# A change to a kernel

A Trainium2 kernel in raw Bass. Each change is traced through the code before it is run; then its result is given, and at the end why.

## The inputs

From the reference program:

~~~python
kernel_name = 'mk_conv_attn_hybrid_d2_conv_nchw256_r2_6672eb'
~~~

The reference program's inputs, by name, type and shape:

~~~text
x: float32 [8, 128, 32, 32]
L0_conv_Wq: float32 [64, 128]
L0_conv_bq: float32 [64]
L0_conv_Wk: float32 [64, 128]
L0_conv_bk: float32 [64]
L0_conv_Wv: float32 [64, 128]
L0_conv_bv: float32 [64]
L0_conv_Wo: float32 [128, 64]
L0_conv_bo: float32 [128]
L1_attn_W_in: float32 [584, 128]
L1_attn_conv_w: float32 [320, 4]
L1_attn_conv_b: float32 [320]
L1_attn_dt_bias: float32 [8]
L1_attn_A_log: float32 [8]
L1_attn_Dp: float32 [8]
L1_attn_gnorm_w: float32 [256]
L1_attn_norm_w: float32 [128]
L1_attn_W_out: float32 [128, 256]
L1_ffn_router_w: float32 [8, 128]
L1_ffn_w1: float32 [8, 128, 128]
L1_ffn_b1: float32 [8, 128]
L1_ffn_w2: float32 [8, 128, 128]
L1_ffn_b2: float32 [8, 128]
~~~

## The kernel

This version passes the check below. Parts that the changes do not touch are left out, as marked.

~~~python
from contextlib import ExitStack
import concourse.bass as bass
from concourse import mybir
ALU = mybir.AluOpType
ACT = mybir.ActivationFunctionType
F32 = mybir.dt.float32
F32R = mybir.dt.float32r
AX_X = mybir.AxisListType.X
# ... lines 9 to 15 stand in the diff
    B, C, N = x.shape
    DK = bqk.shape[0] // 2
    DV = wv.shape[1]
    NT = N // P
    GN_EPS = 1e-5
    R = N // DV
# ... lines 22 to 24 left out
    HD = DI // NH
# ... lines 26 to 32 stand in the diff
    EXPERT_STEPS = 18
    with ExitStack() as ctx:
        def sb(name, shape, dt=F32):
            return ctx.enter_context(nc.sbuf_tensor(name, shape, dt))
        def sem(name):
# ... lines 38 to 48 stand in the diff
        gm = sb("gm", [P, B, 2])
        gvar = sb("gvar", [P, B])
# ... lines 51 to 67 left out
        ones_f = sb("ones_f", [P, P])
# ... lines 69 to 72 left out
        def asb(name, shape, dt=F32):
            return A.enter_context(nc.sbuf_tensor(name, shape, dt))
        def msb(name, shape, dt=F32):
            return M.enter_context(nc.sbuf_tensor(name, shape, dt))
# ... lines 77 to 89 stand in the diff
        o_t = asb("o_t", [P, N])
        o_n = asb("o_n", [P, NT, DV])
# ... lines 92 to 95 left out
        gmean = asb("gmean", [P, P])
        w_qk = asb("w_qk", [P, 2 * DK])
# ... lines 98 to 116 stand in the diff
        dta = msb("dta", [P, NT * NH])
# ... lines 118 to 127 left out
        for u in range(2):
            xs.append(msb(f"xs{u}", [P, NT, DI]))
            zs.append(msb(f"zs{u}", [P, 2, N]))
# ... lines 131 to 137 stand in the diff
        eo = [msb(f"eo{u}", [P, NT * NH]) for u in range(2)]
# ... lines 139 to 147 left out
        srs = msb("srs", [P, NT])
# ... lines 149 to 195 left out
        picture_loaded = sem("picture_loaded")
# ... lines 197 to 217 left out
        pv_product = sem("pv_product")
        o_parts_copied = sem("o_parts_copied")
        o_folded = sem("o_folded")
# ... lines 221 to 226 stand in the diff
        e_weights_split = sem("e_weights_split")
# ... lines 228 to 247 left out
        e_sum_turned = sem("e_sum_turned")
# ... lines 249 to 257 stand in the diff
        m_residual_ready = sem("m_residual_ready")
        m_normed_turned = sem("m_normed_turned")
        m_xh_ready = sem("m_xh_ready")
        m_xl_ready = sem("m_xl_ready")
# ... lines 262 to 274 left out
        m_inner_ready = sem("m_inner_ready")
# ... lines 276 to 294 left out
        m_x_updated = sem("m_x_updated")
        m_dve_step = sem("m_dve_step")
        m_rstd_ready = sem("m_rstd_ready")
        m_gated_ready = sem("m_gated_ready")
        m_squares_summed = sem("m_squares_summed")
# ... lines 300 to 307 left out
        T = ps[:, 4:6, :]
        O = ps[:, 6:8, :]
        lo_banks, hi_banks = ps[:, 0:2, :], ps[:, 2:4, :]
# ... lines 311 to 324 left out
        def by_picture(b, banks):
            return O if isinstance(b, int) and b == 0 else banks
        def attended(engine, body):
            body(0, 0, True, False)
            with engine.Fori(0, B // 2 - 1) as i:
                for odd in range(2):
                    body(2 * i + (1 + odd), 1 - odd, False, False)
            body(B - 1, 1, False, True)
        @block.sync
# ... lines 334 to 340 stand in the diff
                    sp.wait_ge(picture_loaded, 16 * (b + 1))
# ... lines 342 to 397 left out
            with sp.Fori(0, B // 2) as i:
                for u in range(2):
# ... lines 400 to 403 left out
                    sp.sem_inc(out_free, 1)
        @block.gpsimd
        def _(pool):
            nc.gpsimd.memset(decf[:], 0.0)
            nc.gpsimd.memset(neg_one[:], -1.0)
            nc.gpsimd.memset(neg_half[:], -0.5).then_inc(consts_set, 1)
            pool.wait_ge(consts_set, 1)
            for n, (b0, b1) in enumerate(stat_groups):
# ... lines 412 to 428 stand in the diff
                    pool.wait_ge(m_x_gathered, 3 * b + 2)
                if c >= 2 or not isinstance(b, int) or b > 0:
                    pool.wait_ge(m_y_product, NT * b + c - 1)
                nc.gpsimd.tensor_tensor(heads(xdt[c % 2][:]), heads(xs[u][:, c, :]), per_head(dts[u][:, c, :]),
                                        ALU.mult).then_inc(m_xdt_ready, 1)
            def decayed(b, u):
                pool.wait_ge(m_row_factors_spread, 64 * (b + 1))
                pool.sem_inc(wait_carrier, 1)
# ... lines 437 to 449 left out
            def weighted(b, u):
# ... lines 451 to 454 left out
                for c0, c1 in ((0, 4), (4, NT - 1)):
                    nc.gpsimd.tensor_tensor(
                        xw[:, c0:c1, :].rearrange("p c (h d) -> p (c h) d", h=NH),
                        xs[u][:, c0:c1, :].rearrange("p c (h d) -> p (c h) d", h=NH),
                        wend[u][:, c0:c1, :].rearrange("p c (h o) -> p (c h) o", o=1).to_broadcast([P, (c1 - c0) * NH, HD]),
                        ALU.mult).then_inc(m_xw_ready, 1)
# ... lines 461 to 472 stand in the diff
                    if c + 1 < NT:
# ... lines 474 to 490 left out
            def start_sum(b, u):
# ... lines 492 to 494 left out
                nc.gpsimd.tensor_tensor(acc[u][:].rearrange("p t c -> p (t c)"), X[:, b, :],
                                        un[:].rearrange("p t c -> p (t c)"), ALU.add).then_inc(e_sum_started, 1)
            def experts(b, u, first, last):
# ... lines 498 to 505 stand in the diff
            scanned(pool, scan)
# ... lines 507 to 509 left out
        def _(pe):
# ... lines 511 to 515 left out
            def scores(b, u, j, start=False):
# ... lines 517 to 525 left out
                for h in range(2):
                    last = nc.tensor.matmul(S[j % 2][:, h, :], q_b[u][:, j * P:(j + 1) * P],
                                            k_a[u][:, h * BANK:(h + 1) * BANK], start=False, stop=True)
                last.then_inc(scores_ready, 1)
# ... lines 530 to 536 stand in the diff
            def values(b):
# ... lines 538 to 551 left out
            def pv(b, u, h, quarter):
                if quarter == 0:
                    pe.wait_ge(pt_left_ready, NT * b + 4 * (h + 1))
                    pe.wait_ge(pt_right_ready, NT * b + 4 * (h + 1))
                    if h == 0 and not (isinstance(b, int) and b == B - 1):
                        pe.wait_ge(v_ready, b + 2)
# ... lines 558 to 564 stand in the diff
            def fold_parts(b):
# ... lines 566 to 569 left out
# ... lines 570 to 584 stand in the diff
                        if late_pv[quarter] == slot:
# ... lines 586 to 598 left out
            def attend(b, u, first, last):
                for j in range(NT):
                    if j + 2 < NT:
                        scores(b, u, j + 2)
                    elif not last:
                        scores(b + 1, 1 - u, j + 2 - NT)
                    beside(b, u, first, last, j)
                    turn(b, j, start=first)
# ... lines 607 to 616 stand in the diff
                        pe.wait_ge(var_ready, 3)
            def cols(banks, t, w):
                q = BANK // w
                return banks[:, t // q, (t % q) * w:(t % q + 1) * w]
# ... lines 621 to 624 left out
            def group(b, u, g, h):
# ... lines 626 to 631 stand in the diff
                        pe.wait_ge(m_conv_ready, 3 * b + 1)
                r = slice(h * BANK, (h + 1) * BANK)
                last = split((hi_banks, lo_banks, hi_banks)[g][:, h, :], (w_xh[:, g, :], w_xl[:, g, :]),
# ... lines 635 to 660 stand in the diff
                    nc.tensor.matmul(o, xh[:, r], w_dt[:].rearrange("p k h -> p (k h)"), start=True, stop=False)
                    last = nc.tensor.matmul(o, xl[:, r], w_dt[:].rearrange("p k h -> p (k h)"), start=False, stop=True)
                last.then_inc(m_z_product, 1)
            def gates(b, u, g, h):
# ... lines 665 to 676 left out
            def turn_x(b, u, g):
# ... lines 678 to 766 left out
            def scan(b, u, first, last):
                for c in range(NT):
                    if c == 0:
                        decay(b, u, 0, first)
                        if not first:
                            pe.wait_ge(m_gated_ready, NT * b)
# ... lines 773 to 780 stand in the diff
# ... lines 781 to 785 left out
                    if c >= 2 or not first:
                        pe.wait_ge(m_gated_ready, NT * b + c - 1)
# ... lines 788 to 797 left out
                    elif c == 4:
                        pe.wait_ge(e_weights_split, 1)
                        pe.wait_ge(m_x_updated, B - 1)
                        logits(0, 0)
                    elif c == 6:
# ... lines 803 to 812 stand in the diff
                    if at == slot:
                        part(b, u, *of)
# ... lines 815 to 899 left out
            pe.wait_ge(m_xl_ready, 1)
# ... lines 901 to 912 stand in the diff
            pe.wait_ge(m_gated_ready, NT * B)
# ... lines 914 to 922 left out
        def _(act):
# ... lines 924 to 927 left out
            def k_high(b, u):
                nc.scalar.activation(k_a[u][0:DK].rearrange("p (a n) -> p a n", a=2), O[DK:2 * DK],
                                     ACT.Identity, bias=b_qk[DK:2 * DK, 0:1]).then_inc(qk_high_ready, 1)
            def exponentials(b, u, j, start=False):
# ... lines 932 to 934 left out
                nc.scalar.activation(probs[:, j % 2, :].rearrange("p (a n) -> p a n", a=2), S[j % 2], ACT.Exp,
# ... lines 936 to 942 stand in the diff
                act.wait_ge(pv_product, 2 * b + 2)
                nc.scalar.activation(o_t[:].rearrange("p (a n) -> p a n", a=2), O, ACT.Copy).then_inc(o_parts_copied, 1)
# ... lines 945 to 951 left out
            def attend(b, u, first, last):
                for j in range(NT):
                    if j + 1 < NT:
                        exponentials(b, u, j + 1, start=first)
# ... lines 956 to 970 stand in the diff
                    if j == NT - 1 and last:
# ... lines 972 to 999 stand in the diff
                nc.scalar.activation(two(cacc[u][:, g, :]), banks, ACT.Identity, bias=cb[:, g:g + 1],
                                     scale=cw[:, g, DCONV - 1:DCONV]).then_inc(m_tap_ready, 1)
            def steps(b, u):
                act.wait_ge(m_z_product, 3 * b + 1)
                nc.scalar.activation(dtp[:].rearrange("p t k h -> p (t k h)"), lo_banks[:, 0, 0:2 * NT * NH],
                                     ACT.Copy).then_inc(m_dt_copied, 1)
            def silus(b, u):
# ... lines 1007 to 1015 left out
            def softplus(b, u):
# ... lines 1017 to 1032 left out
            def gather_b(b, u):
# ... lines 1034 to 1045 left out
                                     ACT.Exp).then_inc(m_decay_ready, 1)
# ... lines 1047 to 1054 stand in the diff
                    if not last:
# ... lines 1056 to 1064 stand in the diff
                    if not last:
# ... lines 1066 to 1068 left out
                    elif c == 3:
# ... lines 1070 to 1079 stand in the diff
                        part(b, u, *of)
            def token_norm(b):
# ... lines 1082 to 1085 left out
                for t in range(NT):
                    last = nc.scalar.activation(un[:, t, :], X[:, b, t * P:(t + 1) * P], ACT.Identity,
                                                bias=enb[:, t:t + 1], scale=ers[:, t:t + 1])
# ... lines 1089 to 1124 left out
            k_high(0, 0)
            exponentials(0, 0, 0, start=True)
            attended(act, attend)
            copy_o(B - 1)
            for part, of, _ in act_parts[4:]:
                part(0, 0, *of)
            act.wait_ge(attention_done, 1)
            scanned(act, scan)
            square(B - 1, NT - 1)
            act.wait_ge(m_x_updated, B)
# ... lines 1135 to 1139 left out
        def _(dve):
# ... lines 1141 to 1147 stand in the diff
            own = [0]
            def link(ins):
                own[0] += 1
                ins.then_inc(dve_linked, 1)
# ... lines 1152 to 1165 left out
            def prepare_mamba():
# ... lines 1167 to 1183 left out
                link(nc.vector.tensor_scalar(a_neg[:], a_neg[:], -1.0, None, ALU.mult))
# ... lines 1185 to 1191 stand in the diff
                nc.vector.scalar_tensor_tensor(q_a[u][DK:2 * DK].rearrange("p (a n) -> p a n", a=2), O[0:DK],
                                               b_qk[0:DK, 0:1],
                                               q_a[u][0:DK].bitcast(F32).rearrange("p (a n) -> p a n", a=2),
                                               ALU.add, ALU.subtract).then_inc(qk_low_ready, 1)
# ... lines 1196 to 1201 left out
            def v_parts(b, u):
                dve.wait_ge(v_product, b + 1)
                v_bias = b_v[:].rearrange("p (o v) -> p o v", o=1).to_broadcast([P, NT, DV])
                nc.vector.tensor_tensor(v_f[u][:], O[:, 0, :].rearrange("p (k v) -> p k v", v=DV), v_bias,
                                        ALU.add).then_inc(v_ready, 1)
            def maximum(b, j):
                dve.wait_ge(scores_ready, NT * b + j + 1)
# ... lines 1209 to 1215 stand in the diff
                nc.vector.reciprocal(rinv[:], rsum[u][:]).then_inc(sum_inverse_ready, 1)
                dve.wait_ge(sum_inverse_ready, b + 1)
                dve.wait_ge(o_folded, b + 1)
                nc.vector.tensor_tensor(o_n[:], O[:, 0, :].rearrange("p (k v) -> p k v", v=DV),
                                        rinv[:].rearrange("p (k o) -> p k o", o=1).to_broadcast([P, NT, DV]),
# ... lines 1221 to 1238 stand in the diff
                    if slot == q_low_at:
# ... lines 1240 to 1244 left out
            def attend(b, u, first, last):
                for j in range(NT):
                    if j + 2 < NT:
                        maximum(b, j + 2)
# ... lines 1249 to 1256 stand in the diff
                        own[0] += 1
                        dve.wait_ge(dve_linked, own[0])
                        moments(1)
                    if j == 1 and first:
                        variances(1)
                    if first and 1 <= j < B - 1:
                        aggregated = statistics(j + 1)
                    if first and j == NT - 1:
                        link(aggregated)
                        moments(2)
                        variances(2)
                    if j < NT - 1:
# ... lines 1269 to 1278 stand in the diff
                return t.rearrange("p (h d) -> p h d", h=NH)
            def per_head(t, d=HD):
                return t.rearrange("p (h o) -> p h o", o=1).to_broadcast([t.shape[0], NH, d])
            def tile(t, banks=lo_banks):
                return banks[:, t // 4, (t % 4) * P:(t % 4 + 1) * P]
            def front(b, u):
# ... lines 1285 to 1287 left out
                def step(ins):
# ... lines 1289 to 1310 stand in the diff
                    banks = (hi_banks, lo_banks, hi_banks)[g][0:rows].rearrange("p a n -> p (a n)")
                    if k == 1:
                        dve.wait_ge(m_tap_ready, 3 * b + g + 1)
                    ins = nc.vector.scalar_tensor_tensor(cacc[u][0:rows, g, k:N], banks[:, 0:N - k],
# ... lines 1315 to 1320 left out
                def steps():
                    dve.wait_ge(m_dt_copied, b + 1)
                    step(nc.vector.tensor_tensor(dtr[:], dtp[:, :, 0, :], dtp[:, :, 1, :], ALU.add))
                    step(nc.vector.tensor_tensor(dtr[:], dtr[:],
                                                 dtb[:].rearrange("p (o h) -> p o h", o=1).to_broadcast([P, NT, NH]),
                                                 ALU.add))
                    nc.vector.scalar_tensor_tensor(dta[:], xf, -1.0, xf, ALU.mult,
                                                   ALU.max).then_inc(m_exponent_ready, 1)
                def softplus(half):
# ... lines 1330 to 1342 left out
                def exponents():
# ... lines 1344 to 1352 left out
                def ends():
                    dve.wait_ge(m_factors_ready, b + 1)
                    nc.vector.tensor_tensor(wend[u][:].rearrange("p c h -> p (c h)"), eo[u][:], df,
                                            ALU.mult).then_inc(m_wend_ready, 1)
                def inner():
                    assert n[0] == DVE_FRONT_STEPS, n
                    dve.wait_ge(m_inner_product, b + 1)
                    nc.vector.tensor_tensor(g_sb[u][:], hi_banks.rearrange("p a (t s) -> p (a t) s", s=P),
# ... lines 1361 to 1371 stand in the diff
                                               g_sb[u][:, c:c + 1, :].to_broadcast([P, NH, P]),
                                               ALU.min, ALU.mult).then_inc(m_mix_ready, 1)
            def states(b):
                dve.wait_ge(m_increments_product, b + 1)
                dve.wait_ge(m_decf_ready, 2 * b + 2)
                nc.vector.tensor_tensor_scan(state[:].rearrange("p g d c -> p (g d c)"),
                                             decf[:].rearrange("p g d c -> p (g d c)"),
                                             ps[:, 7, 0:2 * DS * (NT - 1)], 0.0, ALU.mult,
                                             ALU.add).then_inc(m_state_ready, 1)
            def mean_square(b):
                dve.wait_ge(m_squares_summed, b + 1)
                nc.vector.tensor_scalar(sve[:].rearrange("p (k a) -> p a k", a=2), ps[:, 6:8, DI:DI + NT // 2], 1.0 / DI, GN2_EPS, ALU.mult,
                                        ALU.add).then_inc(m_square_mean_ready, 1)
# ... lines 1385 to 1393 stand in the diff
                    if at == slot:
                        part(*of)
            def scan(b, u, first, last):
                if not last:
                    parts = front(b + 1, 1 - u)
                else:
                    statistics, low, largest, places, softmax, weights, turned, biases = scores(0, 0)
# ... lines 1401 to 1441 left out
                def step(ins):
                    n[0] += 1
                    ins.then_inc(e_dve_step, 1)
                    dve.wait_ge(e_dve_step, EXPERT_STEPS * b + n[0])
                def statistics():
                    for t in range(NT):
                        last = nc.vector.bn_stats(est[:, t, :], X[:, b, t * P:(t + 1) * P])
                    step(last)
                    dve.sem_inc(wait_carrier, 1)
                    for t in range(NT):
                        last = nc.vector.bn_aggr(emv[:, t, :], est[:, t, :])
                    step(last)
                    nc.vector.tensor_scalar(eve[:], emv[:, :, 1], LN_EPS, None, ALU.add).then_inc(e_var_ready, 1)
# ... lines 1455 to 1520 left out
            first_parts = front(0, 0)
# ... lines 1522 to 1533 left out
            attended(dve, attend)
# ... lines 1535 to 1547 stand in the diff
def kernel(**inputs):
    import numpy as np
    import concourse.bacc as bacc
    from concourse.bass_utils import run_bass_kernel_spmd as run
# ... lines 1552 to 1563 stand in the diff
    }
# ... lines 1565 to 1604 left out
    for name in _INS:
        v = np.ascontiguousarray(a[name])
        arrays[f"in_{name}"] = v
        args.append(nc.dram_tensor(f"in_{name}", v.shape, mybir.dt.from_np(v.dtype), kind="ExternalInput").ap())
# ... lines 1609 to 1612 left out
~~~

## The check

Each version is built for the chip and then run in the instruction-level simulator with its race detector on. The run must end, and the outputs must be finite and agree with the reference within bounds. A version can fail by a data race, a semaphore race, a deadlock, NaN or inf, wrong values, a read of memory that it has not written, or a refusal by the build. The simulator fills memory that was never written with NaN and refuses most reads of bytes that still belong to an earlier tile.

## Change 1, to the kernel above

~~~diff
--- before.py
+++ after.py
@@ -9,7 +9,7 @@
 AX_XY = mybir.AxisListType.XY
 P = 128
 BANK = 512
-def hybrid_kernel(nc, x, wqk, bqk, wv, bv_rows, wo2, bo, ident, fold, group_mean,
+def hybrid_kernel(nc, x, x_tok, wqk, bqk, wv, bv_rows, wo2, bo, ident, fold, group_mean,
                   wz, wx, norm_w, conv_w, conv_b, dt_bias, a_log, d_skip, wout, gnorm_w,
                   tri, ones, sel_rows, head_rows,
                   router, w1, b1, w2, b2_blocks, iota8, out):
@@ -26,7 +26,7 @@
     DS = 32
     DCONV = conv_w.shape[2]
     LN_EPS = 1e-5
-    DVE_FRONT_STEPS = 18
+    DVE_FRONT_STEPS = 15
     F32_EPS = 2.0 ** -23
     GN2_EPS = 1e-5
     NE = w1.shape[1]
@@ -38,11 +38,17 @@
             return ctx.enter_context(nc.semaphore(name))
         ps = ctx.enter_context(nc.psum_tensor("ps", [P, 8, BANK], F32))
         b_qk = sb("b_qk", [P, 1])
-        b_o = sb("b_o", [P, 1])
         id_f = sb("id_f", [P, P])
         neg_half = sb("neg_half", [P, 2 * NT])
         neg_one = sb("neg_one", [P, NT])
         X = sb("X", [P, B, N])
+        bst = sb("bst", [P, NT, 6])
+        bmv = sb("bmv", [P, NT, 2])
+        bve = sb("bve", [P, 2, NT])
+        nmean = sb("nmean", [P, NT])
+        rs = sb("rs", [P, B, 2, NT])
+        rp1 = sb("rp1", [P, B, NT])
+        rnb = sb("rnb", [P, B, 2, NT])
         gst = sb("gst", [P, B, 2, 6])
         gmv = sb("gmv", [P, B, 2])
         gE = sb("gE", [P, B, 2])
@@ -77,13 +83,13 @@
         q_a, q_b, k_a = [asb("q_a0", [P, N], F32R)], [asb("q_b0", [P, N], F32R)], [asb("k_a0", [P, N], F32R)]
         xn = asb("xn", [P, N])
         v_f = [asb("v_f0", [P, NT, DV])]
-        pt = [asb("pt0", [P, NT, N])]
+        pt = asb("pt", [P, NT, N])
         q_a.append(asb("q_a1", [P, N], F32R))
         q_b.append(asb("q_b1", [P, N], F32R))
         k_a.append(asb("k_a1", [P, N], F32R))
         v_f.append(asb("v_f1", [P, NT, DV]))
         probs = asb("probs", [P, 2, N])
-        pt.append(asb("pt1", [P, NT, N]))
+        xc = asb("xc", [P, B, N])
         nmax = asb("nmax", [P, NT])
         rsum = [asb(f"rsum{u}", [P, NT]) for u in range(2)]
         rinv = asb("rinv", [P, NT])
@@ -98,19 +104,11 @@
         w_v = asb("w_v", [P, DV])
         b_v = asb("b_v", [P, DV])
         w_o = asb("w_o", [P, P])
+        b_o = asb("b_o", [P, P])
         A.close()
-        xc = msb("xc", [P, N])
         xt = msb("xt", [P, NT, P])
         xh = msb("xh", [P, N], F32R)
         xl = msb("xl", [P, N], F32R)
-        bst = msb("bst", [P, NT, 6])
-        bmv = msb("bmv", [P, NT, 2])
-        bve = msb("bve", [P, 2, NT])
-        nmean = msb("nmean", [P, NT])
-        rs = msb("rs", [P, 2, NT])
-        rp1 = msb("rp1", [P, NT])
-        rnb = msb("rnb", [P, 2, NT])
-        res = [msb("res0", [P, NT, P])]
         cacc = [msb("cacc0", [P, 3, N])]
         dtp = msb("dtp", [P, NT, 2, NH])
         dtr = msb("dtr", [P, NT, NH])
@@ -131,7 +129,6 @@
             c_dec.append(msb(f"c_dec{u}", [P, NT, 2, P]))
             b_tok.append(msb(f"b_tok{u}", [P, NT, DS]))
             g_sb.append(msb(f"g_sb{u}", [P, NT, P]))
-        res.append(msb("res1", [P, NT, P]))
         cacc.append(msb("cacc1", [P, 3, N]))
         dts = [msb(f"dts{u}", [P, NT, NH]) for u in range(2)]
         wend = [msb(f"wend{u}", [P, NT, NH]) for u in range(2)]
@@ -221,6 +218,9 @@
         o_normed = sem("o_normed")
         wo_product = sem("wo_product")
         x_updated = sem("x_updated")
+        tokens_loaded = [sem("first_tokens_loaded"), sem("other_tokens_loaded")]
+        x_biased = sem("x_biased")
+        m_moments_step = sem("m_moments_step")
         out_stored = sem("out_stored")
         out_free = sem("out_free")
         e_weights_loaded = sem("e_weights_loaded")
@@ -249,9 +249,7 @@
         e_out_ready = sem("e_out_ready")
         e_dve_step = sem("e_dve_step")
         e_weights_high = sem("e_weights_high")
-        m_x_copied = sem("m_x_copied")
         m_rows_written = sem("m_rows_written")
-        m_tokens_turned = sem("m_tokens_turned")
         m_var_ready = sem("m_var_ready")
         m_scales_ready = sem("m_scales_ready")
         m_normed = sem("m_normed")
@@ -334,7 +332,7 @@
         def _(sp):
             def load_pictures(b0, b1):
                 for b in range(b0, b1):
-                    sp.dma_start(X[:, b, :], x[b]).then_inc(picture_loaded, 16)
+                    sp.dma_start(xc[:, b, :], x[b]).then_inc(picture_loaded, 16)
                     if b == 0:
                         for dst, src in loads[:9]:
                             sp.dma_start(dst[:], src).then_inc(attn_weights_loaded, 16)
@@ -412,17 +410,25 @@
                 pool.wait_ge(var_ready, n + 1)
                 nc.gpsimd.tensor_tensor(grs[:, b0:b1], gvar[:, b0:b1], neg_half[:, b0:b1],
                                         ALU.pow).then_inc(rstd_ready, 1)
+            for b in range(B):
+                if b == 0:
+                    pool.wait_ge(tokens_loaded[0], 16 * 2)
+                elif b == 2:
+                    pool.wait_ge(tokens_loaded[1], 16 * (B - 2))
+                xb = X[:, b, :].rearrange("p (t c) -> p t c", c=P)
+                nc.gpsimd.tensor_tensor(xb, xb, b_o[:].rearrange("p (o c) -> p o c", o=1).to_broadcast([P, NT, P]),
+                                        ALU.add).then_inc(x_biased, 1)
             def heads(t):
                 return t.rearrange("p (h d) -> p h d", h=NH)
             def per_head(t):
                 return t.rearrange("p (h o) -> p h o", o=1).to_broadcast([t.shape[0], NH, HD])
-            def norms(b, u):
+            def norms(b):
                 pool.wait_ge(m_var_ready, b + 1)
-                nc.gpsimd.tensor_tensor(rs[:], bve[:], neg_half[:, 0:2 * NT].rearrange("p (n t) -> p n t", n=2),
+                nc.gpsimd.tensor_tensor(rs[:, b], bve[:], neg_half[:, 0:2 * NT].rearrange("p (n t) -> p n t", n=2),
                                         ALU.pow).then_inc(m_rstd_ready, 1)
                 pool.wait_ge(m_rstd_ready, b + 1)
-                nc.gpsimd.tensor_tensor(rp1[:], rs[:, 0, :], ones_f[:, 0:NT], ALU.add)
-                nc.gpsimd.tensor_tensor(rnb[:], rs[:], nmean[:].rearrange("p (o t) -> p o t", o=1).to_broadcast([P, 2, NT]),
+                nc.gpsimd.tensor_tensor(rp1[:, b], rs[:, b, 0, :], ones_f[:, 0:NT], ALU.add)
+                nc.gpsimd.tensor_tensor(rnb[:, b], rs[:, b], nmean[:].rearrange("p (o t) -> p o t", o=1).to_broadcast([P, 2, NT]),
                                         ALU.mult).then_inc(m_scales_ready, 1)
             def operand(b, u, c):
                 if c == 0:
@@ -461,12 +467,13 @@
             def root(b):
                 pool.wait_ge(m_square_mean_ready, b + 1)
                 nc.gpsimd.tensor_tensor(srs[:], sve[:], neg_half[:, 0:NT], ALU.pow).then_inc(m_rms_ready, 1)
-            root_at, norms_at = 0, 0.5
+            root_at = 0
+            def attend(b, u, first, last):
+                if not first:
+                    norms(b - 1)
             def beside(b, u, first, last, slot):
                 if slot == root_at and not first:
                     root(b - 1)
-                if slot == norms_at and not last:
-                    norms(b + 1, 1 - u)
             def scan(b, u, first, last):
                 for c in range(NT):
                     beside(b, u, first, last, c)
@@ -498,8 +505,8 @@
                 if not last:
                     norm(b + 1, 1 - u)
                     start_sum(b + 1, 1 - u)
-            norms(0, 0)
-            pool.wait_ge(x_updated, 2 * B)
+            attended(pool, attend)
+            norms(B - 1)
             decayed(0, 0)
             operand(0, 0, 0)
             weighted(0, 0)
@@ -530,7 +537,7 @@
             def projections(b):
                 pe.wait_ge(xn_ready, b + 1)
                 if not isinstance(b, int) or b > 1:
-                    pe.wait_ge(x_updated, 2 * (b - 1))
+                    pe.wait_ge(x_updated, b - 1)
                 for h in range(2):
                     last = nc.tensor.matmul(O[:, h, :], w_qk[:], xn[:, h * BANK:(h + 1) * BANK], start=True, stop=True)
                 last.then_inc(qk_product, 1)
@@ -558,7 +565,7 @@
                 for e in range(2):
                     k = 2 * quarter + e
                     last = nc.tensor.matmul(O[e * DV:(e + 1) * DV, h, :], v_f[u][:, k, :],
-                                            pt[u][:, k, h * BANK:(h + 1) * BANK],
+                                            pt[:, k, h * BANK:(h + 1) * BANK],
                                             start=(quarter == 0), stop=(quarter == 3), tile_position=(0, e * DV))
                 if quarter == 3:
                     last.then_inc(pv_product, 1)
@@ -570,15 +577,17 @@
                 last.then_inc(o_folded, 1)
             def out_projection(b):
                 pe.wait_ge(o_normed, b + 1)
-                for e in range(2):
-                    r = slice(64 * e, 64 * e + 64)
-                    last = nc.tensor.matmul(O[:, 1 - e, :], w_o[r, :], o_n[r].rearrange("p j v -> p (j v)"),
-                                            start=True, stop=True)
+                pe.sem_inc(wait_carrier, 1)
+                for j in range(NT):
+                    for e in range(2):
+                        r = slice(64 * e, 64 * e + 64)
+                        last = nc.tensor.matmul(O[r, j // 4, j % 4 * P:(j % 4 + 1) * P], o_n[r, j, :], w_o[r, :],
+                                                start=True, stop=True, tile_position=(64 * e, 64 * e))
                 last.then_inc(wo_product, 1)
             late_pv = [0.5, 0.5, 1, 1]
             fold_at, out_at = 1.5, 2.5
-            projections_at, values_at = 3, 5
-            early_pv = [6, 6.5, 7, 7.5]
+            projections_at, values_at = 3, 5.5
+            early_pv = [6.5, 7, 7, 7.5]
             def beside(b, u, first, last, slot):
                 if not first:
                     for quarter in range(4):
@@ -607,10 +616,8 @@
                     beside(b, u, first, last, j + 0.5)
                     if j == 1 and first:
                         group_means(1)
-                    if j == 3 and last:
-                        pe.wait_ge(x_updated, 2 * b)
-                        turn_in(0)
                     if j == 6 and last:
+                        pe.wait_ge(x_updated, b)
                         turn_normed(0, 0)
                     if j == 7 and first:
                         group_means(2)
@@ -626,6 +633,8 @@
                 if h == 0:
                     if g == 0:
                         pe.wait_ge(m_xl_ready, b + 1)
+                        if not isinstance(b, int) or b > 1:
+                            pe.wait_ge(m_x_updated, b - 1)
                     elif g == 1:
                         pe.wait_ge(m_dt_copied, b + 1)
                     else:
@@ -635,26 +644,15 @@
                              (xh[:, r], xl[:, r]))
                 if h == 1:
                     last.then_inc(m_group_product, 1)
-            def turn_in(b):
-                pe.wait_ge(m_x_copied, b + 1)
+            def turn_normed(b, u):
+                pe.wait_ge(m_normed, b + 1)
                 if not isinstance(b, int) or b > 0:
                     pe.wait_ge(m_x_gathered, 3 * b)
                 for t in range(NT):
-                    last = nc.tensor.transpose(cols(by_picture(b, lo_banks), t, P), xc[:, t * P:(t + 1) * P], id_f[:])
-                last.then_inc(m_tokens_turned, 1)
-            def turn_normed(b, u):
-                pe.wait_ge(m_normed, b + 1)
-                if isinstance(b, int) and b == 0:
-                    pe.wait_ge(m_residual_ready, 1)
-                else:
-                    pe.wait_ge(m_inner_ready, b)
-                if not isinstance(b, int) or b > 1:
-                    pe.wait_ge(m_x_updated, b - 1)
-                for t in range(NT):
-                    last = nc.tensor.transpose(cols(by_picture(b, hi_banks), t, P), xt[:, t, :], id_f[:])
+                    last = nc.tensor.transpose(cols(by_picture(b, lo_banks), t, P), xt[:, t, :], id_f[:])
                 last.then_inc(m_normed_turned, 1)
             def steps(b, u):
-                pe.wait_ge(m_residual_ready, b + 1)
+                pe.wait_ge(m_xl_ready, b + 1)
                 for t in range(NT):
                     r = slice(t * P, (t + 1) * P)
                     o = lo_banks[:, 0, 2 * t * NH:2 * (t + 1) * NH]
@@ -773,8 +771,6 @@
                             sum_of_squares(b - 1, NT - 2)
                             sum_of_squares(b - 1, NT - 1)
                             out_product(b - 1)
-                        if not last:
-                            turn_in(b + 1)
                     if not last:
                         pieces(b + 1, 1 - u, c - 0.25)
                     if c + 1 < NT:
@@ -803,10 +799,10 @@
                         turn_weights(0, 0)
                     elif c == 7:
                         second_biases(0)
-            pe_parts = [(turn_normed, (), 1.5), (group, (0, 0), 3), (group, (0, 1), 3), (steps, (), 3),
-                        (group, (1, 0), 3.5), (group, (1, 1), 3.5), (group, (2, 0), 4.5),
-                        (group, (2, 1), 4.5), (cumulate, (), 5), (gates, (0, 0), 6), (gates, (0, 1), 6),
-                        (gates, (1, 0), 6), (gates, (1, 1), 6), (turn_x, (0,), 6), (turn_x, (1,), 6),
+            pe_parts = [(turn_normed, (), 0.5), (steps, (), 1.5), (group, (0, 0), 1.5), (group, (0, 1), 1.5),
+                        (group, (1, 0), 2), (group, (1, 1), 2), (group, (2, 0), 3.5),
+                        (group, (2, 1), 3.5), (cumulate, (), 4.5), (gates, (0, 0), 5), (gates, (0, 1), 5),
+                        (gates, (1, 0), 5.5), (gates, (1, 1), 5.5), (turn_x, (0,), 6), (turn_x, (1,), 6.5),
                         (turn_b, (), 6.75), (inner_products, (), 7.5)]
             def pieces(b, u, slot):
                 for part, of, at in pe_parts:
@@ -901,12 +897,14 @@
             for h in range(2):
                 for quarter in range(4):
                     pv(B - 1, 1, h, quarter)
+            steps(0, 0)
             for h in range(2):
                 group(0, 0, 0, h)
             fold_parts(B - 1)
-            steps(0, 0)
+            for h in range(2):
+                group(0, 0, 1, h)
             out_projection(B - 1)
-            for part, of, _ in pe_parts[4:]:
+            for part, of, _ in pe_parts[6:]:
                 part(0, 0, *of)
             pe.wait_ge(attention_done, 1)
             scanned(pe, scan)
@@ -936,7 +934,7 @@
                                      bias=nmax[:, j:j + 1], accum_out=rsum[u][:, j:j + 1]).then_inc(probs_ready, 1)
             def left_turned(b, u, j):
                 act.wait_ge(probs_turned, 2 * (NT * b + j) + 1)
-                nc.scalar.activation(pt[u][:, 0:4, j * P:(j + 1) * P], T[:, 0, :].rearrange("p (k n) -> p k n", n=P),
+                nc.scalar.activation(pt[:, 0:4, j * P:(j + 1) * P], T[:, 0, :].rearrange("p (k n) -> p k n", n=P),
                                      ACT.Copy).then_inc(pt_left_ready, 1)
             o_copy_at, q_high_at, k_high_at = 1, 3.5, 4
             def copy_o(b):
@@ -956,15 +954,16 @@
                     elif not last:
                         exponentials(b + 1, 1 - u, 0)
                     beside(b, u, first, last, j)
-                    if not first and j == 0:
-                        act.wait_ge(pv_product, 2 * b - 1)
+                    if not first and j in (0, 4):
+                        act.wait_ge(pv_product, 2 * b - 1 + j // 4)
                     left_turned(b, u, j)
+                    if first and j in (2, 6):
+                        for k in range(2) if j == 2 else range(2, B):
+                            nc.scalar.dma_start(X[:, k, :], x_tok[k]).then_inc(tokens_loaded[j // 4], 16)
                     beside(b, u, first, last, j + 0.5)
                     if j == 0 and last:
                         act.wait_ge(mamba_weights_loaded, 16 * (len(loads) - 9 + 2))
                         nc.scalar.activation(a_neg[:], a_neg[:], ACT.Exp).then_inc(a_exp_ready, 1)
-                    if j == 2 and last:
-                        fetch(0, 0)
                     if j == 5 and last:
                         normed(0, 0)
                         shortcut(0, 0)
@@ -972,28 +971,24 @@
                         high(0, 0)
             def two(t):
                 return t.rearrange("p (a n) -> p a n", a=2)
-            def fetch(b, u):
-                if not isinstance(b, int) or b > 0:
-                    act.wait_ge(m_tokens_turned, b)
-                nc.scalar.activation(xc[:], X[:, b, :], ACT.Copy).then_inc(m_x_copied, 1)
             def normed(b, u):
                 act.wait_ge(m_scales_ready, b + 1)
+                if not isinstance(b, int) or b > 0:
+                    act.wait_ge(m_normed_turned, b)
                 for t in range(NT):
-                    last = nc.scalar.activation(xt[:, t, :], by_picture(b, lo_banks)[:, t // 4, (t % 4) * P:(t % 4 + 1) * P],
-                                                ACT.Identity, bias=rnb[:, 1, t:t + 1], scale=rs[:, 1, t:t + 1])
+                    last = nc.scalar.activation(xt[:, t, :], X[:, b, t * P:(t + 1) * P], ACT.Identity,
+                                                bias=rnb[:, b, 1, t:t + 1], scale=rs[:, b, 1, t:t + 1])
                 last.then_inc(m_normed, 1)
             def shortcut(b, u):
                 act.wait_ge(m_normed, b + 1)
-                if not isinstance(b, int) or b > 1:
-                    act.wait_ge(m_x_updated, b - 1)
-                    act.wait_ge(m_gated_ready, NT * (b - 1))
                 for t in range(NT):
-                    last = nc.scalar.activation(res[u][:, t, :], by_picture(b, lo_banks)[:, t // 4, (t % 4) * P:(t % 4 + 1) * P],
-                                                ACT.Identity, bias=rnb[:, 0, t:t + 1], scale=rp1[:, t:t + 1])
+                    xb = X[:, b, t * P:(t + 1) * P]
+                    last = nc.scalar.activation(xb, xb, ACT.Identity, bias=rnb[:, b, 0, t:t + 1],
+                                                scale=rp1[:, b, t:t + 1])
                 last.then_inc(m_residual_ready, 1)
             def high(b, u):
                 act.wait_ge(m_normed_turned, b + 1)
-                nc.scalar.activation(two(xh[:]), by_picture(b, hi_banks), ACT.Copy).then_inc(m_xh_ready, 1)
+                nc.scalar.activation(two(xh[:]), by_picture(b, lo_banks), ACT.Copy).then_inc(m_xh_ready, 1)
             def tap(b, u, g):
                 banks = (hi_banks, lo_banks, hi_banks)[g]
                 act.wait_ge(m_group_product, 3 * b + g + 1)
@@ -1047,8 +1042,6 @@
             def scan(b, u, first, last):
                 for c in range(NT):
                     if c == 0:
-                        if not last:
-                            pieces(b + 1, 1 - u, c)
                         if not first:
                             square(b - 1, NT - 1)
                         decays(b, 0, first)
@@ -1056,9 +1049,7 @@
                         pieces(b + 1, 1 - u, c - 0.25)
                     if c + 1 < NT:
                         decays(b, c + 1, first)
-                    if c == 1 and not first:
-                        act.wait_ge(m_squares_summed, b)
-                    if c >= 1 and not last:
+                    if not last:
                         pieces(b + 1, 1 - u, c)
                     if c >= 1:
                         square(b, c - 1)
@@ -1070,10 +1061,9 @@
                         token_high(0, 0)
                     elif c == 5:
                         gate_exponentials(0)
-            act_parts = [(fetch, (), 0), (normed, (), 1.5), (high, (), 2), (shortcut, (), 2.5),
-                         (steps, (), 3), (tap, (0,), 3), (softplus, (), 4.75), (tap, (1,), 4.75),
-                         (factors, (), 5), (tap, (2,), 5), (silus, (), 6), (gather_x, (), 7),
-                         (gather_b, (), 7.5)]
+            act_parts = [(normed, (), -0.25), (high, (), 1), (shortcut, (), 3), (steps, (), 1.5), (tap, (0,), 2),
+                         (softplus, (), 2), (tap, (1,), 2.5), (tap, (2,), 3.5), (factors, (), 4.75),
+                         (silus, (), 5.5), (gather_x, (), 6.5), (gather_b, (), 7)]
             def pieces(b, u, slot):
                 for part, of, at in act_parts:
                     if at == slot:
@@ -1141,7 +1131,7 @@
             def statistics(b):
                 dve.wait_ge(picture_loaded, 16 * (b + 1))
                 for h in range(2):
-                    last = nc.vector.bn_stats(gst[:, b, h, :], X[:, b, h * BANK:(h + 1) * BANK])
+                    last = nc.vector.bn_stats(gst[:, b, h, :], xc[:, b, h * BANK:(h + 1) * BANK])
                 last.then_inc(bn_halves_ready, 1)
                 dve.wait_ge(bn_halves_ready, b + 1)
                 return nc.vector.bn_aggr(gmv[:, b, :], gst[:, b, :, :].rearrange("p h s -> p (h s)"))
@@ -1185,7 +1175,7 @@
             def normalize(b, n):
                 dve.wait_ge(rstd_ready, n + 1)
                 nc.vector.tensor_scalar(xn[:].rearrange("p (r c) -> p r c", r=R),
-                                        X[:, b, :].rearrange("p (c r) -> p r c", r=R), gm[:, b, 0:1],
+                                        xc[:, b, :].rearrange("p (c r) -> p r c", r=R), gm[:, b, 0:1],
                                         grs[:, bass.ds(b, 1)], ALU.subtract, ALU.mult).then_inc(xn_ready, 1)
             def q_low(b, u):
                 dve.wait_ge(qk_high_ready, 2 * b + 1)
@@ -1209,7 +1199,7 @@
                 nc.vector.tensor_reduce(nmax[:, j:j + 1], S[j % 2], AX_XY, ALU.max, negate=True).then_inc(max_ready, 1)
             def right_turned(b, u, j):
                 dve.wait_ge(probs_turned, 2 * (NT * b + j) + 2)
-                nc.vector.tensor_copy(pt[u][:, 4:8, j * P:(j + 1) * P],
+                nc.vector.tensor_copy(pt[:, 4:8, j * P:(j + 1) * P],
                                       T[:, 1, :].rearrange("p (k n) -> p k n", n=P)).then_inc(pt_right_ready, 1)
             def divide(b, u):
                 dve.wait_ge(probs_ready, NT * b + NT)
@@ -1221,18 +1211,37 @@
                                         ALU.mult).then_inc(o_normed, 1)
             def residual(b):
                 dve.wait_ge(wo_product, b + 1)
-                for e in range(2):
-                    xe = X[:, b, :].rearrange("p (j e v) -> p e j v", e=2, v=DV)[:, e]
-                    nc.vector.scalar_tensor_tensor(xe, O[:, 1 - e, :].rearrange("p (j v) -> p j v", v=DV),
-                                                   b_o[:, 0:1], xe, ALU.add, ALU.add).then_inc(x_updated, 1)
-            divide_at, residual_at = 1.5, 2.5
-            normalize_at, q_low_at, k_low_at, v_at = 1.5, 4, 4.5, 5.5
+                dve.wait_ge(x_biased, b + 1)
+                xb = X[:, b, :].rearrange("p (a n) -> p a n", a=2)
+                nc.vector.tensor_tensor(xb, O, xb, ALU.add).then_inc(x_updated, 1)
+            def token_moments(b):
+                def step(ins, k):
+                    ins.then_inc(m_moments_step, 1)
+                    dve.wait_ge(m_moments_step, 3 * b + k)
+                dve.wait_ge(x_updated, b + 1)
+                for t in range(NT):
+                    last = nc.vector.bn_stats(bst[:, t, :], X[:, b, t * P:(t + 1) * P])
+                step(last, 1)
+                dve.sem_inc(wait_carrier, 1)
+                for t in range(NT):
+                    last = nc.vector.bn_aggr(bmv[:, t, :], bst[:, t, :])
+                step(last, 2)
+                if not isinstance(b, int) or b > 0:
+                    dve.wait_ge(m_scales_ready, b)
+                nc.vector.tensor_scalar(nmean[:], bmv[:, :, 0], -1.0, None, ALU.mult)
+                step(nc.vector.tensor_scalar(bve[:, 0, :], bmv[:, :, 1], LN_EPS, None, ALU.add), 3)
+                nc.vector.scalar_tensor_tensor(bve[:, 1, :], bve[:, 0, :], F32_EPS, bmv[:, :, 1],
+                                               ALU.mult, ALU.add).then_inc(m_var_ready, 1)
+            divide_at, residual_at, moments_at = 1.5, 2.5, 3.5
+            normalize_at, q_low_at, k_low_at, v_at = 1.5, 4, 4.5, 6
             def beside(b, u, first, last, slot):
                 if not first:
                     if slot == divide_at:
                         divide(b - 1, 1 - u)
                     if slot == residual_at:
                         residual(b - 1)
+                    if slot == moments_at:
+                        token_moments(b - 1)
                 if not last:
                     if slot == normalize_at:
                         normalize(b + 1, 1 if first else 2)
@@ -1249,8 +1258,8 @@
                     elif not last:
                         maximum(b + 1, j + 2 - NT)
                     beside(b, u, first, last, j)
-                    if not first and j == 0:
-                        dve.wait_ge(pv_product, 2 * b - 1)
+                    if not first and j in (0, 4):
+                        dve.wait_ge(pv_product, 2 * b - 1 + j // 4)
                     right_turned(b, u, j)
                     if j == 0 and first:
                         statistics(1).then_inc(dve_linked, 1)
@@ -1269,10 +1278,8 @@
                         beside(b, u, first, last, j + 0.5)
                     if j == 3 and last:
                         prepare_mamba()
-                    if j == 4 and last:
+                    if j == NT - 1 and last:
                         first_parts[0][0]()
-                    if j == NT - 1 and last:
-                        first_parts[1][0]()
             def two(t):
                 return t.rearrange("p (a n) -> p a n", a=2)
             def heads(t):
@@ -1289,22 +1296,9 @@
                     n[0] += 1
                     ins.then_inc(m_dve_step, 1)
                     dve.wait_ge(m_dve_step, DVE_FRONT_STEPS * b + n[0])
-                def statistics():
-                    dve.wait_ge(m_tokens_turned, b + 1)
-                    for t in range(NT):
-                        last = nc.vector.bn_stats(bst[:, t, :], tile(t, by_picture(b, lo_banks)))
-                    step(last)
-                    dve.sem_inc(wait_carrier, 1)
-                    for t in range(NT):
-                        last = nc.vector.bn_aggr(bmv[:, t, :], bst[:, t, :])
-                    step(last)
-                    nc.vector.tensor_scalar(nmean[:], bmv[:, :, 0], -1.0, None, ALU.mult)
-                    step(nc.vector.tensor_scalar(bve[:, 0, :], bmv[:, :, 1], LN_EPS, None, ALU.add))
-                    nc.vector.scalar_tensor_tensor(bve[:, 1, :], bve[:, 0, :], F32_EPS, bmv[:, :, 1],
-                                                   ALU.mult, ALU.add).then_inc(m_var_ready, 1)
                 def low():
                     dve.wait_ge(m_xh_ready, b + 1)
-                    nc.vector.tensor_tensor(two(xl[:]), by_picture(b, hi_banks), two(xh[:].bitcast(F32)),
+                    nc.vector.tensor_tensor(two(xl[:]), by_picture(b, lo_banks), two(xh[:].bitcast(F32)),
                                             ALU.subtract).then_inc(m_xl_ready, 1)
                 def conv(g, k):
                     rows = P if g < 2 else 2 * DS
@@ -1361,11 +1355,10 @@
                                             tri_f[:].rearrange("p (o s) -> p o s", o=1).to_broadcast([P, NT, P]),
                                             ALU.mult).then_inc(m_inner_ready, 1)
                     dve.wait_ge(m_inner_ready, b + 1)
-                return [(statistics, (), -0.25), (low, (), 2), (conv, (0, 1), 3.5), (conv, (0, 2), 3.5),
-                        (conv, (0, 3), 3.5), (steps, (), 3.5), (conv, (1, 1), 4), (conv, (1, 2), 4),
-                        (conv, (1, 3), 4), (softplus, (0,), 4.5), (softplus, (1,), 4.5),
-                        (exponents, (), 4.5), (conv, (2, 1), 5), (conv, (2, 2), 5), (conv, (2, 3), 5),
-                        (ends, (), 7), (inner, (), 7.5)]
+                return [(low, (), 1), (steps, (), 1.5), (conv, (0, 1), 2), (conv, (0, 2), 2),
+                        (conv, (0, 3), 2), (softplus, (0,), 2.5), (softplus, (1,), 2.5), (conv, (1, 1), 3),
+                        (conv, (1, 2), 3), (conv, (1, 3), 3), (conv, (2, 1), 4), (exponents, (), 4.5),
+                        (conv, (2, 2), 4.5), (conv, (2, 3), 4.5), (ends, (), 5), (inner, (), 7.5)]
             def mixed(b, u, c):
                 dve.wait_ge(m_decay_ready, NT * b + c + 1)
                 nc.vector.scalar_tensor_tensor(mix[c % 2][:], dcy[c % 2][:], 1.0,
@@ -1385,9 +1378,11 @@
             def output(b, u):
                 dve.wait_ge(m_rms_ready, b + 1)
                 dve.wait_ge(m_out_product, b + 1)
+                dve.wait_ge(m_residual_ready, b + 1)
                 for c in range(NT):
                     last = nc.vector.scalar_tensor_tensor(X[:, b, c * P:(c + 1) * P], tile(c, hi_banks),
-                                                          srs[:, c:c + 1], res[u][:, c, :], ALU.mult, ALU.add)
+                                                          srs[:, c:c + 1], X[:, b, c * P:(c + 1) * P],
+                                                          ALU.mult, ALU.add)
                 last.then_inc(m_x_updated, 1)
             def run_at(parts, slot):
                 for part, of, at in parts:
@@ -1535,13 +1530,14 @@
             divide(B - 1, 1)
             residual(B - 1)
             dve.sem_inc(attention_done, 1)
-            for part, of, _ in first_parts[2:]:
+            token_moments(B - 1)
+            for part, of, _ in first_parts[1:]:
                 part(*of)
             scanned(dve, scan)
             mean_square(B - 1)
             output(B - 1, 1)
             scanned(dve, experts)
-_INS = ['x', 'wqk', 'bqk', 'wv', 'bv_rows', 'wo2', 'bo', 'ident', 'fold', 'group_mean',
+_INS = ['x', 'x_tok', 'wqk', 'bqk', 'wv', 'bv_rows', 'wo2', 'bo', 'ident', 'fold', 'group_mean',
         'wz', 'wx', 'norm_w', 'conv_w', 'conv_b', 'dt_bias', 'a_log', 'd_skip', 'wout', 'gnorm_w',
         'tri', 'ones', 'sel_rows', 'head_rows',
         'router', 'w1', 'b1', 'w2', 'b2_blocks', 'iota8']
@@ -1552,12 +1548,13 @@
     g = {k: np.asarray(v) for k, v in inputs.items()}
     a = {
         "x": g["x"].reshape(8, 128, 1024),
+        "x_tok": g["x"].reshape(8, 128, 8, 128).transpose(0, 3, 2, 1).reshape(8, 128, 1024),
         "wqk": np.concatenate([g["L0_conv_Wq"].T, g["L0_conv_Wk"].T], 1),
         "bqk": np.concatenate([g["L0_conv_bq"], g["L0_conv_bk"]])[:, None],
         "wv": g["L0_conv_Wv"].T,
         "bv_rows": np.broadcast_to(g["L0_conv_bv"], (128, 64)),
         "wo2": np.concatenate([g["L0_conv_Wo"].T] * 2, 0),
-        "bo": g["L0_conv_bo"][:, None],
+        "bo": np.broadcast_to(g["L0_conv_bo"], (128, 128)),
         "ident": np.eye(128, dtype=np.float32),
         "fold": np.tile(np.eye(64, dtype=np.float32), (2, 1)),
         "group_mean": np.kron(np.eye(32), np.full((4, 4), 0.25)).astype(np.float32),
~~~

### Trace

1. Hunks in order.
- Signature and `_INS`: `x_tok` added.
- `DVE_FRONT_STEPS`: 18 to 15.
- Base pool: `bst` to `rnb` move in; `rs`, `rp1`, `rnb` gain a B axis.
- A pool: one `pt`; `xc` becomes [P,B,N]; `b_o` becomes [P,P].
- M pool: loses `xc`, the statistics and `res0/1`.
- Semaphores: `tokens_loaded`, `x_biased`, `m_moments_step` added; `m_x_copied`, `m_tokens_turned` dropped.
- SP loads `xc`. Pool adds bias to X and runs `norms` under `attended`.
- PE: `x_updated` counts halve; single `pt`; token-major `out_projection`; `turn_in` gone; `pe_parts` and its tail slice change.
- ACT: two token loads, no `fetch`, `shortcut` in place, new `act_parts`.
- DVE: `token_moments`, new residual, front list, `output` from X, tail slice `[1:]`.
- Host: `x_tok`, `bo` as 128x128.

2. Operands. `x_tok` reshapes to (b, t, p) from channel-major, transposes to (b, p, t, c) and flattens to 1024 columns, so X[:, b, t*128+c] is token t*128+p. `bo` broadcasts over partitions with channels in columns, which matches. `out_projection` uses o_n[r, j, :] (64x64) and w_o[r, :] (64x128), output O[r, bank j//4, 128 columns]. Tiles (0,0) and (64,64) write different quadrants. The Trainium skill's PSUM page makes bank times quadrant the unit of conflict, so the two row tiles do not collide.

3. Does Pool read X before it lands? ACT issues 2 loads at j=2 on `tokens_loaded[0]` and 6 at j=6 on `tokens_loaded[1]`. Pool waits 32 at b=0 and 96 at b=2, the full counts of each. DVE's residual waits `x_biased` b+1. For b=0 it needs 1, and for b=7 it needs 8. Pool's bias loop gives 8.

4. Is the single `pt` overwritten while in use? Columns of h=0 are written by j=0..3 and of h=1 by j=4..7. At b=1, j=0 waits `pv_product` 1 (h=0 of picture 0), and j=4 waits 2 (h=1 of picture 0). Late pv for h=1 sits at slots 0.5, 0.5, 1, 1, before j=4. At b=7 the waits are 13 and 14. Both ACT's and DVE's copies carry the same test, `j in (0, 4)`.

5. M over A now. Using NT=8, DV=64: q_a0 0-4 KiB, q_b0 4-8, k_a0 8-12, xn 12-16, v_f0 16-18, pt 18-50. M gives xt 0-4, xh 4-8, xl 8-12, cacc0 12-24. `cacc0` groups 1 and 2 meet the live `pt`. `tap` waits `m_group_product`, issued on PE after all eight pv calls of picture 7; matmuls complete in program order by the TensorE page, so the reads are over. `xt` at j=5 of the last picture replaces the q_a0 of picture 6, whose scores are already consumed.

6. DVE step count. `token_moments` removes three `step` calls from the front (statistics, aggregate, variance): 18 minus 3 is 15. It uses 3*b+k on its own semaphore. `bmv` of picture b is written only after the wait in `step(last, 1)`, whose increment on a later instruction covers the preceding picture's reads on the same engine, while `nmean` and `bve` wait `m_scales_ready` b before being rewritten. Those close.

7. Tail slices, since lists were renumbered. DVE's first list: index 0 `low`, run by `first_parts[0][0]()` at j=7 of the last picture; the tail takes `[1:]`, starting at `steps`. Complete.
PE's list: 0 `turn_normed`, 1 `steps`, 2-3 group 0, 4-5 group 1, 6 group (2,0). By hand: `turn_normed(0, 0)` at j=6, then `steps(0, 0)`, group 0, group 1; the tail takes `[6:]`. Complete.

8. ACT's list. Old: 0 `fetch`, 1 `normed`, 2 `high`, 3 `shortcut`, 4 `steps`, 5 `tap 0`. New: 0 `normed`, 1 `high`, 2 `shortcut`, 3 `steps`, 4 `tap 0`. The tail is outside every hunk and remains `for part, of, _ in act_parts[4:]:`. It now starts at `tap`. Is `steps(0, 0)` called by hand? The last picture's ACT body calls `normed`, `shortcut` at j=5 and `high` at j=7, and nothing else of the list. After `attended(act, attend)` comes `copy_o(B - 1)`, then the slice. The unprinted ACT lines are unchanged; under the old slice picture 0 already got its one `steps`, so a further hidden call would have been a duplicate. Before the attention loop it would also need `m_z_product` 1, which PE gives only at the tail. Hence picture 0's `m_dt_copied` increment is missing.

9. Who waits? PE tail: pv of picture 7, `steps(0, 0)` (`m_z_product` 1), group(0,0,0,0) and group(0,0,0,1) (`m_group_product` 1), `fold_parts(7)`, then group(0,0,1,0). The printed line there is `elif g == 1: pe.wait_ge(m_dt_copied, b + 1)`, needing 1. The value is 0. PE stops before `out_projection(B - 1)`, so `wo_product` stays 7.
DVE: `divide(7)` passes on `o_folded` 8; `residual(7)` waits `wo_product` 8 and stops. `attention_done`, `x_updated` 8 and `m_var_ready` 8 never come.
Pool: `norms(B - 1)` waits `m_var_ready` 8 and stops.
ACT: `tap(0,0,0)` can run. Scan's later `steps` for picture 1 lies past `act.wait_ge(attention_done, 1)`, which DVE cannot give. Whatever `softplus` waits for, ACT cannot pass that wait.

10. Could an earlier fault come first? `turn_normed(0, 0)` on PE at j=6 needs `m_normed` 1, from ACT j=5, from Pool `norms(0)` inside `attended` at b=1, from DVE moments at slot 3.5 of picture 1. All precede. Its output goes to O by `by_picture`. The PE line `pe.wait_ge(x_updated, b)` with b=7 needs 7, given at slot 2.5 of picture 7. Values at 5.5 of picture 7 do not exist as it is last, and pv of picture 7 into O follows in the tail only if early pv is off for last, which stands in lines left out; that part stays undecided.

11. Weighing: the missing `steps(0, 0)` on ACT holds on every schedule. PE ends in a wait on `m_dt_copied`, DVE on `wo_product`, Pool on `m_var_ready`, and ACT at the latest on `attention_done`. The other traced places close. The forecast is a deadlock at the seam between attention and the first front.

Verdict before the run: it deadlocks (chance of passing: 3 in 100).

### Result

The version deadlocked.

~~~text
DeadlockException: Deadlock detected!
simulate(): machine quiescent with 32 timeline(s) still parked — deadlock:
  core 0 I-129: parked on SemWait { wait: SyncWait { sync_type: semaphore, id: 180, ant_name: Some("m_rows_ready"), wait_mode: sem_ge_imm, wait_value: Some(1), wait_reg: None }, receive_overhead_ns: 0 }
  core 0 I-1564: parked on SemWait { wait: SyncWait { sync_type: semaphore, id: 209, ant_name: Some("m_dt_copied"), wait_mode: sem_ge_imm, wait_value: Some(1), wait_reg: None }, receive_overhead_ns: 29 }
  core 0 I-426: parked on SemWait { wait: SyncWait { sync_type: semaphore, id: 164, ant_name: Some("m_var_ready"), wait_mode: sem_ge_imm, wait_value: Some(8), wait_reg: None }, receive_overhead_ns: 35 }
[cut]
~~~

## Trying a fix

Steps 8 and 9 found it: the message parks I-1564 on `m_dt_copied` 1 and I-426 on `m_var_ready` 8; the rest is cut. `act_parts[4:]` must start at index 3, so that `steps` runs once. The slices `pe_parts[6:]` and `first_parts[1:]` already match their lists.

~~~diff
--- before.py
+++ after.py
@@ -1117,5 +1117,5 @@
             attended(act, attend)
             copy_o(B - 1)
-            for part, of, _ in act_parts[4:]:
+            for part, of, _ in act_parts[3:]:
                 part(0, 0, *of)
             act.wait_ge(attention_done, 1)
~~~

ACT now copies the steps after `copy_o(B - 1)`, once PE has given `m_z_product` 1. That raises `m_dt_copied` to 1, so group 1 and `out_projection(B - 1)` can follow, then `residual`, `token_moments` and Pool's `norms(B - 1)`. No wait in this chain turns back on ACT. The remaining risk is the reordered front inside the scan, which the deadlock hid: its bank reuse rests partly on lines left out. Chance of passing: 77 in 100.

The patched version passed the check.

The run confirms that the one slice was the whole of what the check refused; it was not run on a chip. The message also shows, ahead of the cut, I-129 parked on `m_rows_ready` 1, which the try passes over; the lines that raise that semaphore are left out. It cures the fault: picture 0's ACT `steps` is issued again, with no wait added and no part of the change given up. Calling `steps(0, 0)` by hand after `copy_o(B - 1)`, with the slice left at 4, would serve as well. The pass does not prove the left-out bank reuse on a chip.

## Why change 1 failed

The deciding rule comes from the code: a wait needs its increment to be issued. Before the change `fetch` stood at index 0 of `act_parts`, so `[4:]` began at `steps`, and PE's tail also issued `out_projection(B - 1)` ahead of group 1. A chip would hang as well, since the Trainium skill's page "Debugging Trainium Hangs" lists unsatisfiable semaphore waits as a cause (not run).

The trace in hindsight. The forecast was right, and by the right cause. Steps 8 and 9 decided it, and both hold.

Step 8's exclusion of other calls of `steps` rests partly on ACT lines that are left out; the wait for `m_dt_copied` 1 in the message supports it. Step 9 leaves open what `softplus` waits for, which does not matter because `attention_done` never comes.

Step 2 concludes too much from the page that it names. That page also quotes a vendor guide by which different row tiles cannot access one PSUM bank at the same time, and the error between row tiles that it reports as measured is for one bank and one quadrant. Two row tiles in different quadrants of one bank are therefore not settled for a chip; this has no part in the deadlock.

Step 10 left the reuse of O undecided. For the tail's own pv calls, the printed `pe.wait_ge(m_xl_ready, 1)` ahead of them orders them after `low`'s read. Early pv in the last picture stays unprinted; the pass of the patched version speaks for it in the simulator only.

To carry over. When a change removes or reorders entries of a part list, recompute every slice and index into that list on each engine, including those outside the diff, and check that each part of the first picture is issued exactly once, at a place that its engine reaches without first passing a wait that depends on that part's own increment.
